# A change to a kernel

A Trainium2 kernel in raw Bass. Each change is traced through the code before it is run; then its result is given, and at the end why.

## The inputs

From the reference program:

~~~python
kernel_name = 'mk_cond_resid_d2_seqx_r4_56b5e0'
_drawn_inputs = setup_inputs
def setup_inputs(seed: int=0):
    np.random.seed(seed)
    _w = jnp.asarray
    def _rec_inputs():
        import jax
        import jax.numpy as jnp
        _rk = jax.random.key(seed)
        x = -0.000125 + 0.9999 * jax.random.normal(jax.random.fold_in(_rk, 1), (128, 64, 512), jnp.float32)
        _lenS = 64 - jax.random.randint(jax.random.fold_in(_rk, 7), (128,), 0, max(1, 64 // 4) + 1, jnp.int32)
        _lenS2 = 64 - jax.random.randint(jax.random.fold_in(_rk, 8), (128,), 0, max(1, 64 // 4) + 1, jnp.int32)
        cond_2048 = 0.000782532 + 0.100527 * jax.random.normal(jax.random.fold_in(_rk, 11), (128, 512), jnp.float32)
        return (x, cond_2048)
    x, cond_2048 = _rec_inputs()
    def _L0_cond_setup():
        import jax, jax.numpy as jnp
        import numpy as np
        key = jax.random.key(seed)
        k1, k2, k3 = jax.random.split(key, 3)
        B, L, D, K = (4, 1024, 512, 4)
        x = jax.random.normal(k1, (B, L, D), dtype=jnp.float32)
        w = jax.random.normal(k2, (K, 1, D), dtype=jnp.float32) * 0.1
        b = jax.random.normal(k3, (D,), dtype=jnp.float32) * 0.1
        return {'x': x, 'w': w, 'b': b}
    _L0_cond_all = _L0_cond_setup()
    _L0_cond_in = {k: v for k, v in _L0_cond_all.items() if k in ('b',)}
    del _L0_cond_all
    def _L1_cond_setup():
        import jax, jax.numpy as jnp
        import numpy as np
        B, T, D = (16, 128, 512)
        key = jax.random.key(seed)
        k0, k1, k2, k3 = jax.random.split(key, 4)
        scale = 1.0 / np.sqrt(D)
        return {'initial_state': jax.random.normal(k0, (B, D), jnp.float32), 'inputs': jax.random.normal(k1, (B, T, D), jnp.float32), 'W_ih': jax.random.normal(k2, (D, 3 * D), jnp.float32) * scale, 'W_hh': jax.random.normal(k3, (D, 3 * D), jnp.float32) * scale, 'b_ih': jnp.zeros((3 * D,), jnp.float32), 'b_hh': jnp.zeros((3 * D,), jnp.float32)}
    _L1_cond_all = _L1_cond_setup()
    _L1_cond_in = {k: v for k, v in _L1_cond_all.items() if k in ('W_ih', 'W_hh', 'b_ih', 'b_hh')}
    del _L1_cond_all
    return {'x': x, 'cond_2048': cond_2048, 'L0_cond_b': _L0_cond_in['b'], 'L1_cond_W_ih': _L1_cond_in['W_ih'], 'L1_cond_W_hh': _L1_cond_in['W_hh'], 'L1_cond_b_ih': _L1_cond_in['b_ih'], 'L1_cond_b_hh': _L1_cond_in['b_hh']}
def setup_inputs(seed=0):
    import zlib
    import numpy as np
    out = dict(_drawn_inputs(seed))
    spreads = {'L1_cond_b_ih': (0.0, 0.1), 'L1_cond_b_hh': (0.0, 0.272)}
    factors = {}
    for name, (base, spread) in spreads.items():
        noise = np.random.default_rng([zlib.crc32(name.encode()), seed]).standard_normal(out[name].shape)
        drawn = base * np.exp(spread * noise) if base else spread * noise
        out[name] = jnp.asarray(drawn.astype(out[name].dtype))
    for name, factor in factors.items():
        out[name] = (out[name] * factor).astype(out[name].dtype)
    return out
~~~

## The kernel

This version passes the check below.

~~~python
from contextlib import ExitStack
import concourse.bass as bass
from concourse import mybir
P = 128
F32 = mybir.dt.float32
F32R = mybir.dt.float32r
ALU = mybir.AluOpType
ACT = mybir.ActivationFunctionType
KW = 4
RING = 4
SLICE = 32
PIECE = 8
BANK = 512
def conv_residual_gru(
    nc: bass.Bass,
    x: bass.AP,
    taps: bass.AP,
    conv_b: bass.AP,
    w_ih: bass.AP,
    w_hh: bass.AP,
    b_ih: bass.AP,
    b_hh: bass.AP,
    out: bass.AP,
):
    B, T, D = x.shape
    K = taps.shape[0]
    NG = w_ih.shape[1]
    assert B == P and 2 * T == P and NG == 3 * D and D == 4 * P == BANK and K >= T and taps.shape[1] == D
    KB = D // P
    CH = D // (2 * P)
    GROUPS = P // SLICE
    PIECES = SLICE // PIECE
    NPIECE = CH * GROUPS * PIECES
    QUAD = 32
    QUADS = P // QUAD
    BPAIRS = BANK // P
    NBANK = CH * P // BPAIRS
    PBANKS = PIECE // BPAIRS
    STRIPS = P // SLICE
    def x_strip(k, q):
        c, g = k // 2, k % 2 * 2 + q // 2
        return c * 2 * P + q % 2 * P + g * SLICE
    R, Z, N = 0, D, 2 * D
    GROUP_BANKS = NBANK // (CH * GROUPS)
    GCOLS = T * 2 * SLICE
    xres = nc.dram_tensor("xres", [2, KB, B, T, 2 * SLICE], F32, kind="Internal").ap()
    top = [2048]
    def place(name, cols, dtype=F32, parts=P):
        t = nc.alloc_sbuf_tensor_at(name, [parts, cols], dtype, offset=top[0])
        top[0] += cols * KW
        return t
    x0_at = top[0]
    x_sb = [place(f"x_sb{c}", B * P) for c in range(CH)]
    x1_at = x0_at + B * P * KW
    toep1_at = top[0]
    top[0] += T * P * KW
    diag_at = top[0]
    diag = [place(f"diag{n}", PIECE * P) for n in range(2)]
    conv_bias = place("conv_bias", D)
    ident = place("ident", P + T)
    window_at = top[0]
    window = place("window", P + T, F32R)
    in_matrix = place("in_matrix", T)
    taps_at = top[0]
    taps_hi, taps_lo = (place(n, CH * P, F32R) for n in ("taps_hi", "taps_lo"))
    toep0_at = top[0]
    top[0] = toep1_at
    toep_span = place("toep_span", (toep0_at - toep1_at) // KW + T * P)
    to_toep0 = (toep0_at - toep1_at) // KW
    toep = [toep_span[:, to_toep0:to_toep0 + T * P], toep_span[:, 0:T * P]]
    stage_at = top[0]
    stages = [place("stage0", GCOLS)]
    assert top[0] <= nc.SBUF_PARTITION_SIZE_BYTES - 64
    QUARTER = B // 4
    assert QUARTER * P == GCOLS
    top[0] = x1_at + 3 * GCOLS * KW
    stages.append(place("stage1", GCOLS))
    assert top[0] == toep1_at
    top[0] = x0_at
    kept = place("kept", GROUPS * GCOLS)
    top[0] = x0_at + (GROUPS - 1) * GCOLS * KW
    stages.append(place("stage2", GCOLS))
    STAGE_OF = (0, 1, 0, 2)
    assert top[0] <= x1_at
    top[0] = stage_at
    taps_sb = place("taps_sb", CH * P)
    taps_plus = place("taps_plus", CH * P)
    lag0_row = place("lag0_row", 1)
    top[0] = taps_at
    h = place("h", D)
    assert top[0] <= toep0_at
    top[0] = x0_at
    x_quads = [place(f"x_quads{n}", D) for n in range(RING)]
    xT = place("xT", D)
    bias_ih = place("bias_ih", NG)
    assert top[0] <= x0_at + GCOLS * KW
    top[0] = window_at
    x0_stored = place("x0_stored", D // 2)
    assert top[0] <= taps_at
    top[0] = toep0_at
    raw = [place(f"w_{name}_raw", KB * NG) for name in ("ih", "hh")]
    assert top[0] <= stage_at + GCOLS * KW
    top[0] = x1_at
    hi, lo = [], []
    for name in ("ih", "hh"):
        hi.append(place(f"w_{name}_hi", KB * NG, F32R))
        lo.append(place(f"w_{name}_lo", KB * NG, F32R))
    assert top[0] <= diag_at
    top[0] = diag_at
    hT_hi, hT_lo, xT_hi, xT_lo = (place(n, D, F32R) for n in ("hT_hi", "hT_lo", "xT_hi", "xT_lo"))
    x0_kept = place("x0_kept", D // 2)
    assert top[0] <= diag_at + (2 * PIECE * P + D) * KW
    top[0] = toep0_at
    xt = [place(f"xt{n}", D) for n in range(RING)]
    bias_hh, bias_rz = place("bias_hh", NG), place("bias_rz", N)
    assert top[0] <= toep0_at + KB * NG * KW
    out_t = [place(f"out_t{n}", D) for n in range(RING)]
    pre_r, pre_z, r, z, n_gate = (place(n, D) for n in ("pre_r", "pre_z", "r", "z", "n_gate"))
    new_h, new_x, reset_h, pre_n = (place(n, D) for n in ("new_h", "new_x", "reset_h", "pre_n"))
    h_less_n = place("h_less_n", D)
    assert top[0] <= stage_at + GCOLS * KW
    def stage(g):
        if g >= GROUPS:
            return kept[:, (g - GROUPS) * GCOLS:(g - GROUPS + 1) * GCOLS]
        return stages[STAGE_OF[g]][:, :]
    ctx = ExitStack()
    with ctx:
        bank = [ctx.enter_context(nc.psum_tensor(f"bank{n}", [P, BANK], F32)) for n in range(8)]
        ps_r, ps_z, ps_in, ps_hn, ps_xT, ps_hT = bank[:6]
        def sem(name):
            return ctx.enter_context(nc.semaphore(name))
        taps_loaded = sem("taps_loaded")
        lag0_row_set = sem("lag0_row_set")
        taps_plus_ready = sem("taps_plus_ready")
        taps_hi_ready = sem("taps_hi_ready")
        taps_lo_ready = sem("taps_lo_ready")
        window_ready = sem("window_ready")
        in_matrix_set = sem("in_matrix_set")
        x_loaded = [sem(f"x_loaded{c}") for c in range(CH)]
        shift_done = sem("shift_done")
        toep_even_ready = sem("toep_even_ready")
        toep_odd_ready = sem("toep_odd_ready")
        bias_loaded = sem("bias_loaded")
        diag_zeroed = sem("diag_zeroed")
        ident_set = sem("ident_set")
        diag_ready = sem("diag_ready")
        conv_done = sem("conv_done")
        stage_ready = sem("stage_ready")
        xres_stored = [sem(f"xres_stored{g}") for g in range(CH * GROUPS)]
        group1_stored = [sem(f"group1_stored{n}") for n in range(2)]
        early_stored = sem("early_stored")
        raw_loaded = [sem(f"raw_loaded_{name}") for name in ("ih", "hh")]
        w_hi_ready = sem("w_hi_ready")
        w_lo_ready = sem("w_lo_ready")
        h0_loaded = sem("h0_loaded")
        x0_stored_loaded = sem("x0_stored_loaded")
        x0_kept_ready = sem("x0_kept_ready")
        bias_ih_loaded = sem("bias_ih_loaded")
        bias_hh_loaded = sem("bias_hh_loaded")
        bias_rz_ready = sem("bias_rz_ready")
        xt_loaded = [sem(f"xt_loaded{n}") for n in range(RING)]
        x_quads_loaded = [sem(f"x_quads_loaded{n}") for n in range(RING)]
        xT0_done = sem("xT0_done")
        xT_ready = sem("xT_ready")
        xT_hi_ready = sem("xT_hi_ready")
        xT_lo_ready = sem("xT_lo_ready")
        hT_done = sem("hT_done")
        hT_hi_ready = sem("hT_hi_ready")
        hT_lo_ready = sem("hT_lo_ready")
        gi_done = sem("gi_done")
        gh_r_done = sem("gh_r_done")
        gh_n_done = sem("gh_n_done")
        gh_z_done = sem("gh_z_done")
        new_x_ready = sem("new_x_ready")
        pre_r_ready = sem("pre_r_ready")
        r_ready = sem("r_ready")
        new_h_ready = sem("new_h_ready")
        reset_h_ready = sem("reset_h_ready")
        pre_n_ready = sem("pre_n_ready")
        n_ready = sem("n_ready")
        h_less_n_ready = sem("h_less_n_ready")
        pre_z_ready = sem("pre_z_ready")
        z_ready = sem("z_ready")
        z_part_ready = sem("z_part_ready")
        h_ready = sem("h_ready")
        out_ready = sem("out_ready")
        out_stored = [sem(f"out_stored{n}") for n in range(RING)]
        ROUNDS = T // RING
        assert T % RING == 0 and ROUNDS >= 3
        def rounds(eng, first, body):
            if first:
                for u in range(RING):
                    body(0, u)
            with eng.Fori(1 if first else 0, ROUNDS - 1) as i:
                for u in range(RING):
                    body(i, u)
            for u in range(RING):
                body(ROUNDS - 1, u)
        def last(i, u):
            return not isinstance(i, bass.RuntimeValue) and i == ROUNDS - 1 and u == RING - 1
        def split_order(which):
            parts = [(k, g) for k in range(KB) for g in (R, Z, N)] if which == 0 else \
                    [(k, g) for g in (R, N, Z) for k in range(KB)]
            return [slice(k * NG + g, k * NG + g + D) for k, g in parts]
        block = ctx.enter_context(nc.Block())
        def to_toeplitz(copy, u):
            first = toep_span[:, u * P:(u + 1) * P]
            both = bass.AP(first.tensor, first.offset, [first.ap[0], [to_toep0, CH], [1, P]])
            return copy(both, bank[u % 8][:, 0:CH * P].rearrange("p (c i) -> p c i", c=CH), in_matrix[:, u:u + 1])
        def load_taps(eng, half):
            for_both = taps[K - T:K, :].rearrange("s (c h i) -> s h c i", c=CH, h=2)[:, half]
            eng.dma_start(taps_sb[half * T:(half + 1) * T, :].rearrange("s (c i) -> s c i", c=CH),
                          for_both).then_inc(taps_loaded, 16)
        @block.sync
        def _(sp):
            def load_x(c, b0, b1):
                for half in range(2):
                    ch = (2 * c + half) * P
                    sp.dma_start(
                        x_sb[c][half * T:(half + 1) * T, b0 * P:b1 * P].rearrange("s (b i) -> s b i", i=P),
                        x[b0:b1, :, ch:ch + P].rearrange("b s i -> s b i"),
                    ).then_inc(x_loaded[c], 16)
            def store_group(g):
                sp.wait_ge(stage_ready, (g + 1) * GROUP_BANKS)
                sp.dma_start(xres[g % 2, g // 2].rearrange("b u e -> b (u e)"), stage(g)).then_inc(xres_stored[g], 16)
            def store_times(g, u0, u1, done):
                columns = slice(u0 * 2 * SLICE, u1 * 2 * SLICE)
                sp.dma_start(xres[g % 2, g // 2, :, u0:u1, :].rearrange("b u e -> b (u e)"),
                             stage(g)[:, columns]).then_inc(done, 16)
            load_taps(sp, 0)
            load_x(0, 0, B)
            load_x(1, 0, 3 * QUARTER)
            store_group(0)
            sp.wait_ge(stage_ready, 2 * GROUP_BANKS)
            for n in range(2):
                store_times(1, n * T // 2, (n + 1) * T // 2, group1_stored[n])
            for n in range(2):
                sp.wait_ge(group1_stored[n], 16)
                load_x(1, 3 * QUARTER + n * QUARTER // 2, 3 * QUARTER + (n + 1) * QUARTER // 2)
            store_group(2)
            store_group(3)
            sp.wait_ge(diag_ready, NPIECE // CH)
            sp.wait_ge(xres_stored[2], 16)
            def load_weights(which, w):
                for k in range(KB):
                    for q in range(STRIPS):
                        row = k * P + q * SLICE if which else x_strip(k, q)
                        sp.dma_start(raw[which][q * SLICE:(q + 1) * SLICE, k * NG:(k + 1) * NG],
                                     w[row:row + SLICE, :]).then_inc(raw_loaded[which], 16)
            load_weights(0, w_ih)
            def load_xt(u, back):
                for g in range(2):
                    sp.dma_start(
                        xt[u][:, :].rearrange("b (k g e) -> b g k e", k=KB, g=2)[:, g],
                        xres[g, :, :, bass.ds(back, 1), :].rearrange("k b o e -> b k (o e)"),
                    ).then_inc(xt_loaded[u], 16)
            def load_x_quads(u, back):
                for q in range(QUADS):
                    g, e = q // 2, q % 2 * SLICE
                    sp.dma_start(
                        x_quads[u][q * QUAD:(q + 1) * QUAD, :].rearrange("p (w a) -> p w a", a=SLICE),
                        xres[g, :, :, bass.ds(back, 1), e:e + SLICE].rearrange("k (Q p) o a -> p (k Q) (o a)", Q=QUADS),
                    ).then_inc(x_quads_loaded[u], 16)
            sp.dma_start(h[:, :], taps).then_inc(h0_loaded, 16)
            sp.wait_ge(xres_stored[3], 16)
            for g in range(2):
                sp.dma_start(x0_stored[:, :].rearrange("b (k g e) -> b g k e", g=2, e=2 * SLICE)[:, g],
                             xres[g, 0:KB // CH, :, T - 1, :].rearrange("k b e -> b k e")).then_inc(x0_stored_loaded, 16)
            store_group(GROUPS)
            load_weights(1, w_hh)
            sp.wait_ge(xres_stored[GROUPS], 16)
            sp.wait_ge(x0_kept_ready, 1)
            sp.dma_start(bias_ih[:, :], b_ih.partition_broadcast(P)).then_inc(bias_ih_loaded, 16)
            late_groups = range(GROUPS + 1, CH * GROUPS)
            sp.wait_ge(stage_ready, NBANK)
            for g in late_groups:
                store_times(g, T - RING, T, early_stored)
            sp.wait_ge(early_stored, 16 * len(late_groups))
            load_x_quads(1, T - 2)
            sp.wait_ge(w_lo_ready, KB * 3)
            sp.dma_start(bias_hh[:, :], b_hh.partition_broadcast(P)).then_inc(bias_hh_loaded, 16)
            load_xt(0, T - 1)
            load_x_quads(2, T - 3)
            load_xt(1, T - 2)
            load_x_quads(3, T - 4)
            for t in (2, 3):
                load_xt(t, T - 1 - t)
            for g in late_groups:
                store_times(g, 0, T - RING, xres_stored[g])
            for g in late_groups:
                sp.wait_ge(xres_stored[g], 16)
            def step(i, u):
                sp.wait_ge(out_ready, i * RING + u + 1)
                t = i * RING + u
                sp.dma_start(out[:, bass.ds(t, 1), :].rearrange("b o d -> b (o d)"),
                             out_t[u][:, :]).then_inc(out_stored[u], 16)
                if isinstance(i, bass.RuntimeValue) or i < ROUNDS - 1:
                    load_xt(u, T - 1 - RING - u - i * RING)
                    load_x_quads(u, T - 1 - RING - u - i * RING)
            rounds(sp, False, step)
            for u in range(RING):
                sp.wait_ge(out_stored[u], 16 * ROUNDS)
        @block.gpsimd
        def _(pool):
            def ones_where(out, base, pattern):
                return nc.gpsimd.affine_select(out=out, in_=out, compare_op=ALU.not_equal, fill=1.0, base=base,
                                               pattern=pattern, channel_multiplier=1)
            nc.gpsimd.memset(lag0_row[:, :], 0.0).then_inc(lag0_row_set, 1)
            for n in range(2):
                pool.wait_ge(lag0_row_set, n + 1)
                ones_where(lag0_row[:, :], 1 - (n + 1) * T, [[0, 1]]).then_inc(lag0_row_set, 1)
            nc.gpsimd.memset(ident[:, :], 0.0).then_inc(ident_set, 1)
            pool.wait_ge(ident_set, 1)
            ones_where(ident[:, :], 0, [[-1, P + T]]).then_inc(ident_set, 1)
            nc.gpsimd.memset(in_matrix[:, :], 1.0).then_inc(in_matrix_set, 1)
            pool.wait_ge(in_matrix_set, 1)
            nc.gpsimd.affine_select(out=in_matrix[0:T, :], in_=in_matrix[0:T, :], compare_op=ALU.is_ge, fill=0.0,
                                    base=T - 1, pattern=[[-1, T]], channel_multiplier=-1).then_inc(in_matrix_set, 1)
            pool.wait_ge(in_matrix_set, 2)
            for n in range(2):
                nc.gpsimd.memset(diag[n][:, :], 0.0).then_inc(diag_zeroed, 1)
            pool.wait_ge(bias_ih_loaded, 16)
            pool.wait_ge(bias_hh_loaded, 16)
            nc.gpsimd.tensor_tensor(bias_rz[:, :], bias_ih[:, 0:N], bias_hh[:, 0:N], ALU.add).then_inc(bias_rz_ready, 1)
        @block.scalar
        def _(act):
            load_taps(act, 1)
            act.dma_start(conv_bias[:, :], conv_b.partition_broadcast(P)).then_inc(bias_loaded, 16)
            act.wait_ge(ident_set, 2)
            nc.scalar.activation(window[:, :], ident[:, :], ACT.Copy).then_inc(window_ready, 1)
            act.wait_ge(taps_plus_ready, CH)
            nc.scalar.activation(taps_hi[:, :], taps_plus[:, :], ACT.Copy).then_inc(taps_hi_ready, 1)
            act.wait_ge(in_matrix_set, 2)
            for u in range(0, T, 2):
                act.wait_ge(shift_done, u + 1)
                to_toeplitz(lambda o, i, m: nc.scalar.activation(o, i, ACT.Identity, scale=m),
                            u).then_inc(toep_even_ready, 1)
            act.wait_ge(diag_zeroed, 2)
            for p in range(NPIECE):
                c, i0 = p // (NPIECE // CH), p % (NPIECE // CH) * PIECE
                if p == 0:
                    act.wait_ge(toep_even_ready, T // 2)
                    act.wait_ge(toep_odd_ready, T // 2)
                if p >= 2:
                    act.wait_ge(conv_done, (p - 1) * PBANKS)
                for half in range(2):
                    rows = slice(half * T, (half + 1) * T)
                    m = nc.scalar.activation(
                        diag[p % 2][rows, :].rearrange("s (i h u) -> s i h u", i=PIECE, h=2)[:, :, half, :],
                        toep[c][rows].rearrange("s (u i) -> s i u", u=T)[:, i0:i0 + PIECE, :], ACT.Copy)
                m.then_inc(diag_ready, 1)
            act.wait_ge(conv_done, NBANK)
            for which in range(2):
                act.wait_ge(raw_loaded[which], 16 * KB * STRIPS)
                for n, cols in enumerate(split_order(which)):
                    nc.scalar.activation(hi[which][:, cols], raw[which][:, cols], ACT.Copy).then_inc(w_hi_ready, 1)
                    if which == 0 and n == 2:
                        act.wait_ge(xT0_done, 1)
                        nc.scalar.activation(xT_hi[:, :], ps_xT[:, :], ACT.Copy).then_inc(xT_hi_ready, 1)
                        act.wait_ge(hT_done, 1)
                        nc.scalar.activation(hT_hi[:, :], ps_hT[:, :], ACT.Copy).then_inc(hT_hi_ready, 1)
            def step(i, u):
                t = i * RING + u
                act.wait_ge(pre_r_ready, t + 1)
                nc.scalar.activation(r[:, :], pre_r[:, :], ACT.Sigmoid).then_inc(r_ready, 1)
                if not last(i, u):
                    act.wait_ge(xT_ready, t + 1)
                    nc.scalar.activation(xT_hi[:, :], xT[:, :], ACT.Copy).then_inc(xT_hi_ready, 1)
                act.wait_ge(pre_n_ready, t + 1)
                nc.scalar.activation(n_gate[:, :], pre_n[:, :], ACT.Tanh).then_inc(n_ready, 1)
                act.wait_ge(pre_z_ready, t + 1)
                nc.scalar.activation(z[:, :], pre_z[:, :], ACT.Sigmoid).then_inc(z_ready, 1)
                if not last(i, u):
                    act.wait_ge(hT_done, t + 2)
                    nc.scalar.activation(hT_hi[:, :], ps_hT[:, :], ACT.Copy).then_inc(hT_hi_ready, 1)
            rounds(act, False, step)
        @block.vector
        def _(dve):
            dve.wait_ge(taps_loaded, 16 * 2)
            dve.wait_ge(lag0_row_set, 3)
            for c in range(CH):
                nc.vector.tensor_scalar(taps_plus[:, (1 - c) * P:(2 - c) * P], taps_sb[:, c * P:(c + 1) * P],
                                        lag0_row[:, 0:1], None, ALU.add).then_inc(taps_plus_ready, 1)
            dve.wait_ge(taps_hi_ready, 1)
            nc.vector.tensor_tensor(taps_lo[:, :], taps_plus[:, :], taps_hi[:, :].bitcast(F32),
                                    ALU.subtract).then_inc(taps_lo_ready, 1)
            dve.wait_ge(in_matrix_set, 2)
            for u in range(1, T, 2):
                dve.wait_ge(shift_done, u + 1)
                to_toeplitz(lambda o, i, m: nc.vector.tensor_scalar(o, i, m, None, ALU.mult),
                            u).then_inc(toep_odd_ready, 1)
            dve.wait_ge(bias_loaded, 16)
            def low_part(lo_out, full, hi_in, hi_ready, lo_ready, count):
                dve.wait_ge(hi_ready, count)
                nc.vector.tensor_tensor(lo_out[:, :], full[:, :], hi_in[:, :].bitcast(F32),
                                        ALU.subtract).then_inc(lo_ready, 1)
            for m in range(NBANK):
                g, i0 = m // GROUP_BANKS, m % GROUP_BANKS * BPAIRS
                c = g // GROUPS
                dve.wait_ge(conv_done, m + 1)
                if i0 == 0 and g == 2:
                    dve.wait_ge(xres_stored[0], 16)
                if i0 == 0 and g == GROUPS - 1:
                    dve.wait_ge(conv_done, (g + 1) * GROUP_BANKS)
                if i0 == 0 and g == CH * GROUPS - 1:
                    dve.wait_ge(xres_stored[GROUPS - 1], 16)
                i1 = (g % GROUPS) * SLICE + i0
                bias = conv_bias[:, c * 2 * P:(c + 1) * 2 * P].rearrange("b (h i) -> b i h", h=2)
                nc.vector.tensor_tensor(
                    stage(g).rearrange("b (u h i) -> b i h u", h=2, i=SLICE)[:, i0:i0 + BPAIRS],
                    bank[m % 8][:, :].rearrange("b (i h u) -> b i h u", i=BPAIRS, h=2),
                    bias[:, i1:i1 + BPAIRS, :].unsqueeze(3).to_broadcast([P, BPAIRS, 2, T]),
                    ALU.add,
                ).then_inc(stage_ready, 1)
            dve.wait_ge(stage_ready, NBANK)
            nc.vector.tensor_copy(
                x0_kept[:, :].rearrange("b (g e) -> b g e", g=GROUPS),
                kept[:, :].rearrange("b (g u e) -> b g u e", g=GROUPS, u=T)[:, :, T - 1, :],
            ).then_inc(x0_kept_ready, 1)
            for which in range(2):
                for n, cols in enumerate(split_order(which)):
                    dve.wait_ge(w_hi_ready, which * KB * 3 + n + 1)
                    nc.vector.tensor_tensor(lo[which][:, cols], raw[which][:, cols], hi[which][:, cols].bitcast(F32),
                                            ALU.subtract).then_inc(w_lo_ready, 1)
                    if which == 0 and n == 2:
                        low_part(xT_lo, ps_xT, xT_hi, xT_hi_ready, xT_lo_ready, 1)
                    if which == 0 and n == 5:
                        low_part(hT_lo, ps_hT, hT_hi, hT_hi_ready, hT_lo_ready, 1)
            def step(i, u):
                t = i * RING + u
                dve.wait_ge(gi_done, t + 1)
                nc.vector.tensor_tensor(new_x[:, :], ps_in[:, :], bias_ih[:, N:NG], ALU.add).then_inc(new_x_ready, 1)
                if not last(i, u):
                    nxt = (u + 1) % RING
                    dve.wait_ge(x_quads_loaded[nxt], 16 * QUADS * (i + 1))
                    dve.wait_ge(xT_lo_ready, t + 1)
                    nc.vector.transpose(xT[:, :], x_quads[nxt][:, :]).then_inc(xT_ready, 1)
                if not isinstance(i, bass.RuntimeValue) and i == 0 and u == 0:
                    dve.wait_ge(bias_rz_ready, 1)
                dve.wait_ge(gh_r_done, t + 1)
                nc.vector.tensor_tensor(pre_r[:, :], ps_r[:, :], bias_rz[:, R:R + D], ALU.add).then_inc(pre_r_ready, 1)
                if not last(i, u):
                    low_part(xT_lo, xT, xT_hi, xT_hi_ready, xT_lo_ready, t + 2)
                dve.wait_ge(gh_n_done, t + 1)
                nc.vector.tensor_tensor(new_h[:, :], ps_hn[:, :], bias_hh[:, N:NG], ALU.add).then_inc(new_h_ready, 1)
                dve.wait_ge(new_h_ready, t + 1)
                dve.wait_ge(r_ready, t + 1)
                nc.vector.tensor_tensor(reset_h[:, :], new_h[:, :], r[:, :], ALU.mult).then_inc(reset_h_ready, 1)
                dve.wait_ge(reset_h_ready, t + 1)
                nc.vector.tensor_tensor(pre_n[:, :], reset_h[:, :], new_x[:, :], ALU.add).then_inc(pre_n_ready, 1)
                dve.wait_ge(n_ready, t + 1)
                nc.vector.tensor_tensor(h_less_n[:, :], h[:, :], n_gate[:, :],
                                        ALU.subtract).then_inc(h_less_n_ready, 1)
                dve.wait_ge(gh_z_done, t + 1)
                nc.vector.tensor_tensor(pre_z[:, :], ps_z[:, :], bias_rz[:, Z:Z + D], ALU.add).then_inc(pre_z_ready, 1)
                dve.wait_ge(h_less_n_ready, t + 1)
                dve.wait_ge(z_ready, t + 1)
                nc.vector.tensor_tensor(h_less_n[:, :], z[:, :], h_less_n[:, :], ALU.mult).then_inc(z_part_ready, 1)
                dve.wait_ge(z_part_ready, t + 1)
                nc.vector.tensor_tensor(h[:, :], n_gate[:, :], h_less_n[:, :], ALU.add).then_inc(h_ready, 1)
                dve.wait_ge(h_ready, t + 1)
                dve.wait_ge(xt_loaded[u], 32 * (i + 1))
                if isinstance(i, bass.RuntimeValue) or i > 0:
                    dve.wait_ge(out_stored[u], 16 * i)
                for c in range(CH):
                    m = nc.vector.tensor_tensor(
                        out_t[u][:, c * 2 * P:(c + 1) * 2 * P].rearrange("b (h g i) -> b h g i", h=2, g=GROUPS),
                        xt[u][:, c * 2 * P:(c + 1) * 2 * P].rearrange("b (g h i) -> b h g i", h=2, g=GROUPS),
                        h[:, c * 2 * P:(c + 1) * 2 * P].rearrange("b (h g i) -> b h g i", h=2, g=GROUPS),
                        ALU.add)
                m.then_inc(out_ready, 1)
                if not last(i, u):
                    low_part(hT_lo, ps_hT, hT_hi, hT_hi_ready, hT_lo_ready, t + 2)
            dve.wait_ge(h0_loaded, 16)
            dve.wait_ge(bias_ih_loaded, 16)
            dve.wait_ge(w_lo_ready, 2 * KB * 3)
            rounds(dve, True, step)
        @block.tensor
        def _(pe):
            pe.wait_ge(window_ready, 1)
            pe.wait_ge(taps_lo_ready, 1)
            for u in range(T):
                if u >= 8:
                    pe.wait_ge(toep_odd_ready if u % 2 else toep_even_ready, (u - 8) // 2 + 1)
                for part in (taps_hi, taps_lo):
                    mm = nc.tensor.matmul(bank[u % 8][:, 0:CH * P], window[:, u:u + P], part[:, :],
                                          start=part is taps_hi, stop=part is taps_lo)
                mm.then_inc(shift_done, 1)
            pe.wait_ge(toep_even_ready, T // 2)
            pe.wait_ge(toep_odd_ready, T // 2)
            for p in range(NPIECE):
                c, i0 = p // (NPIECE // CH), p % (NPIECE // CH) * PIECE
                if i0 == 0:
                    pe.wait_ge(x_loaded[c], 16 * 2 * (3 if c else 1))
                pe.wait_ge(diag_ready, p + 1)
                for j in range(PIECE):
                    m = (p * PIECE + j) // BPAIRS
                    if j % BPAIRS == 0 and m >= 8:
                        pe.wait_ge(stage_ready, m - 7)
                    mm = nc.tensor.matmul(
                        bank[m % 8][:, j % BPAIRS * P:(j % BPAIRS + 1) * P],
                        x_sb[c][:, :].rearrange("s (b i) -> s i b", b=B)[:, i0 + j, :],
                        diag[p % 2][:, j * P:(j + 1) * P], start=True, stop=True)
                    if j % BPAIRS == BPAIRS - 1:
                        mm.then_inc(conv_done, 1)
            def transpose(psum, done, block_of):
                for k in range(KB):
                    mm = nc.tensor.transpose(psum[:, k * P:(k + 1) * P], block_of(k), ident[:, 0:P])
                mm.then_inc(done, 1)
            def h_block(k):
                return h[:, k * P:(k + 1) * P]
            def block_product(psum, part_hi, part_lo, which, gate, k, start, stop):
                rows = slice(k * P, (k + 1) * P)
                cols = slice(k * NG + gate, k * NG + gate + D)
                for n, (a, w) in enumerate(((part_hi, hi), (part_hi, lo), (part_lo, hi))):
                    mm = nc.tensor.matmul(psum[:, :], a[:, rows], w[which][:, cols],
                                          start=start and n == 0, stop=stop and n == 2)
                return mm
            def product(psum, part_hi, part_lo, which, gate, start, stop):
                for k in range(KB):
                    mm = block_product(psum, part_hi, part_lo, which, gate, k,
                                       start and k == 0, stop and k == KB - 1)
                return mm
            def x_product(psum, gate, stop):
                return product(psum, xT_hi, xT_lo, 0, gate, True, stop)
            def h_product(psum, gate, start):
                return product(psum, hT_hi, hT_lo, 1, gate, start, True)
            pe.wait_ge(ident_set, 2)
            pe.wait_ge(h0_loaded, 16)
            pe.wait_ge(stage_ready, NBANK - 2)
            transpose(ps_hT, hT_done, h_block)
            pe.wait_ge(stage_ready, NBANK)
            pe.wait_ge(x0_stored_loaded, 32)
            pe.wait_ge(x0_kept_ready, 1)
            transpose(ps_xT, xT0_done,
                      lambda k: (x0_stored, x0_kept)[k // 2][:, k % 2 * P:(k % 2 + 1) * P])
            pe.wait_ge(xT_lo_ready, 1)
            for k in range(KB):
                pe.wait_ge(w_lo_ready, 3 * (k + 1))
                for psum, gate, stop in ((ps_r, R, False), (ps_z, Z, False), (ps_in, N, True)):
                    mm = block_product(psum, xT_hi, xT_lo, 0, gate, k, k == 0, stop and k == KB - 1)
            mm.then_inc(gi_done, 1)
            def weights_ready(i, u, gate):
                if not isinstance(i, bass.RuntimeValue) and i == 0 and u == 0:
                    pe.wait_ge(w_lo_ready, KB * (3 + (R, N, Z).index(gate) + 1))
            def step(i, u):
                t = i * RING + u
                pe.wait_ge(hT_lo_ready, t + 1)
                weights_ready(i, u, R)
                h_product(ps_r, R, False).then_inc(gh_r_done, 1)
                weights_ready(i, u, N)
                h_product(ps_hn, N, True).then_inc(gh_n_done, 1)
                weights_ready(i, u, Z)
                h_product(ps_z, Z, False).then_inc(gh_z_done, 1)
                if not last(i, u):
                    pe.wait_ge(xT_lo_ready, t + 2)
                    pe.wait_ge(pre_r_ready, t + 1)
                    x_product(ps_r, R, False)
                    pe.wait_ge(new_x_ready, t + 1)
                    x_product(ps_in, N, True)
                    pe.wait_ge(h_ready, t + 1)
                    transpose(ps_hT, hT_done, h_block)
                    pe.wait_ge(pre_z_ready, t + 1)
                    x_product(ps_z, Z, False).then_inc(gi_done, 1)
            rounds(pe, True, step)
_INS = ["x", "cond_2048", "L0_cond_b", "L1_cond_W_ih", "L1_cond_W_hh", "L1_cond_b_ih", "L1_cond_b_hh"]
_OUTS = [((128, 64, 512), "float32")]
def kernel(**inputs):
    import numpy as _np
    import concourse.bacc as _bacc
    from concourse import mybir as _mybir
    from concourse.bass_utils import run_bass_kernel_spmd as _run
    nc = _bacc.Bacc("TRN2", target_bir_lowering=False, num_devices=1, dynamic_dma_scratch_size=1024)
    arrays, args = {}, []
    for name in _INS:
        a = _np.ascontiguousarray(inputs[name])
        arrays[f"in_{name}_dram"] = a
        args.append(nc.dram_tensor(f"in_{name}_dram", a.shape, _mybir.dt.from_np(a.dtype), kind="ExternalInput").ap())
    for i, (shape, dtype) in enumerate(_OUTS):
        dt = _mybir.dt.from_np(_np.dtype(dtype))
        args.append(nc.dram_tensor(f"out_{i}_dram", shape, dt, kind="ExternalOutput").ap())
    conv_residual_gru(nc, *args)
    r = _run(nc, [arrays], core_ids=[0])
    return r.results[0]["out_0_dram"]
~~~

## The check

Each version is built for the chip and then run in the instruction-level simulator with its race detector on. The run must end, and the outputs must be finite and agree with the reference within bounds. A version can fail by a data race, a semaphore race, a deadlock, NaN or inf, wrong values, a read of memory that it has not written, or a refusal by the build. The simulator fills memory that was never written with NaN and refuses most reads of bytes that still belong to an earlier tile.

## Change 1, to the kernel above

~~~diff
--- before.py
+++ after.py
@@ -90,7 +90,8 @@
     h = place("h", D)
     assert top[0] <= toep0_at
     top[0] = x0_at
-    x_quads = [place(f"x_quads{n}", D) for n in range(RING)]
+    x_quads1 = place("x_quads1", D)
+    bias_hh = place("bias_hh", NG)
     xT = place("xT", D)
     bias_ih = place("bias_ih", NG)
     assert top[0] <= x0_at + GCOLS * KW
@@ -112,7 +113,9 @@
     assert top[0] <= diag_at + (2 * PIECE * P + D) * KW
     top[0] = toep0_at
     xt = [place(f"xt{n}", D) for n in range(RING)]
-    bias_hh, bias_rz = place("bias_hh", NG), place("bias_rz", N)
+    x_quads0, x_quads2, x_quads3 = (place(f"x_quads{n}", D) for n in (0, 2, 3))
+    x_quads = [x_quads0, x_quads1, x_quads2, x_quads3]
+    bias_rz = place("bias_rz", N)
     assert top[0] <= toep0_at + KB * NG * KW
     out_t = [place(f"out_t{n}", D) for n in range(RING)]
     pre_r, pre_z, r, z, n_gate = (place(n, D) for n in ("pre_r", "pre_z", "r", "z", "n_gate"))
@@ -152,6 +155,7 @@
         raw_loaded = [sem(f"raw_loaded_{name}") for name in ("ih", "hh")]
         w_hi_ready = sem("w_hi_ready")
         w_lo_ready = sem("w_lo_ready")
+        w_lo_pool_ready = sem("w_lo_pool_ready")
         h0_loaded = sem("h0_loaded")
         x0_stored_loaded = sem("x0_stored_loaded")
         x0_kept_ready = sem("x0_kept_ready")
@@ -161,6 +165,8 @@
         xt_loaded = [sem(f"xt_loaded{n}") for n in range(RING)]
         x_quads_loaded = [sem(f"x_quads_loaded{n}") for n in range(RING)]
         xT0_done = sem("xT0_done")
+        xT0_hi_ready = sem("xT0_hi_ready")
+        xT0_lo_ready = sem("xT0_lo_ready")
         xT_ready = sem("xT_ready")
         xT_hi_ready = sem("xT_hi_ready")
         xT_lo_ready = sem("xT_lo_ready")
@@ -187,21 +193,33 @@
         out_stored = [sem(f"out_stored{n}") for n in range(RING)]
         ROUNDS = T // RING
         assert T % RING == 0 and ROUNDS >= 3
-        def rounds(eng, first, body):
-            if first:
+        def rounds(eng, peel_first, body):
+            if peel_first:
                 for u in range(RING):
                     body(0, u)
-            with eng.Fori(1 if first else 0, ROUNDS - 1) as i:
+            with eng.Fori(1 if peel_first else 0, ROUNDS - 1) as i:
                 for u in range(RING):
                     body(i, u)
             for u in range(RING):
                 body(ROUNDS - 1, u)
+        def first(i, u):
+            return not isinstance(i, bass.RuntimeValue) and i == 0 and u == 0
         def last(i, u):
             return not isinstance(i, bass.RuntimeValue) and i == ROUNDS - 1 and u == RING - 1
         def split_order(which):
             parts = [(k, g) for k in range(KB) for g in (R, Z, N)] if which == 0 else \
                     [(k, g) for g in (R, N, Z) for k in range(KB)]
-            return [slice(k * NG + g, k * NG + g + D) for k, g in parts]
+            return [(k, g, slice(k * NG + g, k * NG + g + D)) for k, g in parts]
+        def on_pool(which, k, g):
+            return (k > 0 and g == N) if which == 0 else (k >= 2 and g == Z)
+        def number(which, k, g):
+            parts = [(w, kk, gg) for w in range(which + 1) for kk, gg, _ in split_order(w)]
+            parts = parts[:parts.index((which, k, g)) + 1]
+            return sum(on_pool(*part) == on_pool(which, k, g) for part in parts)
+        LOW_DVE, LOW_POOL = number(1, 1, Z), number(1, KB - 1, Z)
+        def low_weights(eng, which, cols):
+            return eng.tensor_tensor(lo[which][:, cols], raw[which][:, cols],
+                                     hi[which][:, cols].bitcast(F32), ALU.subtract)
         block = ctx.enter_context(nc.Block())
         def to_toeplitz(copy, u):
             first = toep_span[:, u * P:(u + 1) * P]
@@ -211,6 +229,11 @@
             for_both = taps[K - T:K, :].rearrange("s (c h i) -> s h c i", c=CH, h=2)[:, half]
             eng.dma_start(taps_sb[half * T:(half + 1) * T, :].rearrange("s (c i) -> s c i", c=CH),
                           for_both).then_inc(taps_loaded, 16)
+        def store_times(eng, g, u0, u1, done):
+            columns = slice(u0 * 2 * SLICE, u1 * 2 * SLICE)
+            eng.dma_start(xres[g % 2, g // 2, :, u0:u1, :].rearrange("b u e -> b (u e)"),
+                         stage(g)[:, columns]).then_inc(done, 16)
+        late_groups = range(GROUPS + 1, CH * GROUPS)
         @block.sync
         def _(sp):
             def load_x(c, b0, b1):
@@ -223,17 +246,13 @@
             def store_group(g):
                 sp.wait_ge(stage_ready, (g + 1) * GROUP_BANKS)
                 sp.dma_start(xres[g % 2, g // 2].rearrange("b u e -> b (u e)"), stage(g)).then_inc(xres_stored[g], 16)
-            def store_times(g, u0, u1, done):
-                columns = slice(u0 * 2 * SLICE, u1 * 2 * SLICE)
-                sp.dma_start(xres[g % 2, g // 2, :, u0:u1, :].rearrange("b u e -> b (u e)"),
-                             stage(g)[:, columns]).then_inc(done, 16)
             load_taps(sp, 0)
             load_x(0, 0, B)
             load_x(1, 0, 3 * QUARTER)
             store_group(0)
             sp.wait_ge(stage_ready, 2 * GROUP_BANKS)
             for n in range(2):
-                store_times(1, n * T // 2, (n + 1) * T // 2, group1_stored[n])
+                store_times(sp, 1, n * T // 2, (n + 1) * T // 2, group1_stored[n])
             for n in range(2):
                 sp.wait_ge(group1_stored[n], 16)
                 load_x(1, 3 * QUARTER + n * QUARTER // 2, 3 * QUARTER + (n + 1) * QUARTER // 2)
@@ -270,15 +289,12 @@
             load_weights(1, w_hh)
             sp.wait_ge(xres_stored[GROUPS], 16)
             sp.wait_ge(x0_kept_ready, 1)
-            sp.dma_start(bias_ih[:, :], b_ih.partition_broadcast(P)).then_inc(bias_ih_loaded, 16)
-            late_groups = range(GROUPS + 1, CH * GROUPS)
-            sp.wait_ge(stage_ready, NBANK)
-            for g in late_groups:
-                store_times(g, T - RING, T, early_stored)
             sp.wait_ge(early_stored, 16 * len(late_groups))
             load_x_quads(1, T - 2)
-            sp.wait_ge(w_lo_ready, KB * 3)
+            sp.dma_start(bias_ih[:, :], b_ih.partition_broadcast(P)).then_inc(bias_ih_loaded, 16)
             sp.dma_start(bias_hh[:, :], b_hh.partition_broadcast(P)).then_inc(bias_hh_loaded, 16)
+            sp.wait_ge(w_lo_ready, number(0, KB - 1, Z))
+            sp.wait_ge(w_lo_pool_ready, number(0, KB - 1, N))
             load_xt(0, T - 1)
             load_x_quads(2, T - 3)
             load_xt(1, T - 2)
@@ -286,7 +302,7 @@
             for t in (2, 3):
                 load_xt(t, T - 1 - t)
             for g in late_groups:
-                store_times(g, 0, T - RING, xres_stored[g])
+                store_times(sp, g, 0, T - RING, xres_stored[g])
             for g in late_groups:
                 sp.wait_ge(xres_stored[g], 16)
             def step(i, u):
@@ -319,8 +335,15 @@
             pool.wait_ge(in_matrix_set, 2)
             for n in range(2):
                 nc.gpsimd.memset(diag[n][:, :], 0.0).then_inc(diag_zeroed, 1)
+            for which in range(2):
+                for n, (k, g, cols) in enumerate(split_order(which)):
+                    if on_pool(which, k, g):
+                        pool.wait_ge(w_hi_ready, which * KB * 3 + n + 1)
+                        low_weights(nc.gpsimd, which, cols).then_inc(w_lo_pool_ready, 1)
             pool.wait_ge(bias_ih_loaded, 16)
             pool.wait_ge(bias_hh_loaded, 16)
+            pool.wait_ge(w_lo_pool_ready, LOW_POOL)
+            pool.wait_ge(w_lo_ready, number(0, KB - 1, Z))
             nc.gpsimd.tensor_tensor(bias_rz[:, :], bias_ih[:, 0:N], bias_hh[:, 0:N], ALU.add).then_inc(bias_rz_ready, 1)
         @block.scalar
         def _(act):
@@ -349,14 +372,23 @@
                         diag[p % 2][rows, :].rearrange("s (i h u) -> s i h u", i=PIECE, h=2)[:, :, half, :],
                         toep[c][rows].rearrange("s (u i) -> s i u", u=T)[:, i0:i0 + PIECE, :], ACT.Copy)
                 m.then_inc(diag_ready, 1)
+            def x0_hi(half):
+                cols = slice(half * D // 2, (half + 1) * D // 2)
+                act.wait_ge(xT0_done, half + 1)
+                nc.scalar.activation(xT_hi[:, cols], ps_xT[:, cols], ACT.Copy).then_inc(xT0_hi_ready, 1)
             act.wait_ge(conv_done, NBANK)
+            x0_hi(0)
             for which in range(2):
                 act.wait_ge(raw_loaded[which], 16 * KB * STRIPS)
-                for n, cols in enumerate(split_order(which)):
+                for n, (k, g, cols) in enumerate(split_order(which)):
                     nc.scalar.activation(hi[which][:, cols], raw[which][:, cols], ACT.Copy).then_inc(w_hi_ready, 1)
                     if which == 0 and n == 2:
-                        act.wait_ge(xT0_done, 1)
-                        nc.scalar.activation(xT_hi[:, :], ps_xT[:, :], ACT.Copy).then_inc(xT_hi_ready, 1)
+                        act.wait_ge(stage_ready, NBANK)
+                        for late in late_groups:
+                            store_times(act, late, T - RING, T, early_stored)
+                    if which == 0 and n == 4:
+                        x0_hi(1)
+                    if which == 0 and n == 6:
                         act.wait_ge(hT_done, 1)
                         nc.scalar.activation(hT_hi[:, :], ps_hT[:, :], ACT.Copy).then_inc(hT_hi_ready, 1)
             def step(i, u):
@@ -417,14 +449,20 @@
                 x0_kept[:, :].rearrange("b (g e) -> b g e", g=GROUPS),
                 kept[:, :].rearrange("b (g u e) -> b g u e", g=GROUPS, u=T)[:, :, T - 1, :],
             ).then_inc(x0_kept_ready, 1)
+            def x0_lo(half):
+                cols = slice(half * D // 2, (half + 1) * D // 2)
+                dve.wait_ge(xT0_hi_ready, half + 1)
+                nc.vector.tensor_tensor(xT_lo[:, cols], ps_xT[:, cols], xT_hi[:, cols].bitcast(F32),
+                                        ALU.subtract).then_inc(xT0_lo_ready, 1)
+            x0_lo(0)
             for which in range(2):
-                for n, cols in enumerate(split_order(which)):
-                    dve.wait_ge(w_hi_ready, which * KB * 3 + n + 1)
-                    nc.vector.tensor_tensor(lo[which][:, cols], raw[which][:, cols], hi[which][:, cols].bitcast(F32),
-                                            ALU.subtract).then_inc(w_lo_ready, 1)
-                    if which == 0 and n == 2:
-                        low_part(xT_lo, ps_xT, xT_hi, xT_hi_ready, xT_lo_ready, 1)
-                    if which == 0 and n == 5:
+                for n, (k, g, cols) in enumerate(split_order(which)):
+                    if not on_pool(which, k, g):
+                        dve.wait_ge(w_hi_ready, which * KB * 3 + n + 1)
+                        low_weights(nc.vector, which, cols).then_inc(w_lo_ready, 1)
+                    if which == 0 and n == 4:
+                        x0_lo(1)
+                    if which == 0 and n == 8:
                         low_part(hT_lo, ps_hT, hT_hi, hT_hi_ready, hT_lo_ready, 1)
             def step(i, u):
                 t = i * RING + u
@@ -433,14 +471,15 @@
                 if not last(i, u):
                     nxt = (u + 1) % RING
                     dve.wait_ge(x_quads_loaded[nxt], 16 * QUADS * (i + 1))
-                    dve.wait_ge(xT_lo_ready, t + 1)
+                    if not first(i, u):
+                        dve.wait_ge(xT_lo_ready, t)
                     nc.vector.transpose(xT[:, :], x_quads[nxt][:, :]).then_inc(xT_ready, 1)
-                if not isinstance(i, bass.RuntimeValue) and i == 0 and u == 0:
+                if first(i, u):
                     dve.wait_ge(bias_rz_ready, 1)
                 dve.wait_ge(gh_r_done, t + 1)
                 nc.vector.tensor_tensor(pre_r[:, :], ps_r[:, :], bias_rz[:, R:R + D], ALU.add).then_inc(pre_r_ready, 1)
                 if not last(i, u):
-                    low_part(xT_lo, xT, xT_hi, xT_hi_ready, xT_lo_ready, t + 2)
+                    low_part(xT_lo, xT, xT_hi, xT_hi_ready, xT_lo_ready, t + 1)
                 dve.wait_ge(gh_n_done, t + 1)
                 nc.vector.tensor_tensor(new_h[:, :], ps_hn[:, :], bias_hh[:, N:NG], ALU.add).then_inc(new_h_ready, 1)
                 dve.wait_ge(new_h_ready, t + 1)
@@ -448,11 +487,11 @@
                 nc.vector.tensor_tensor(reset_h[:, :], new_h[:, :], r[:, :], ALU.mult).then_inc(reset_h_ready, 1)
                 dve.wait_ge(reset_h_ready, t + 1)
                 nc.vector.tensor_tensor(pre_n[:, :], reset_h[:, :], new_x[:, :], ALU.add).then_inc(pre_n_ready, 1)
+                dve.wait_ge(gh_z_done, t + 1)
+                nc.vector.tensor_tensor(pre_z[:, :], ps_z[:, :], bias_rz[:, Z:Z + D], ALU.add).then_inc(pre_z_ready, 1)
                 dve.wait_ge(n_ready, t + 1)
                 nc.vector.tensor_tensor(h_less_n[:, :], h[:, :], n_gate[:, :],
                                         ALU.subtract).then_inc(h_less_n_ready, 1)
-                dve.wait_ge(gh_z_done, t + 1)
-                nc.vector.tensor_tensor(pre_z[:, :], ps_z[:, :], bias_rz[:, Z:Z + D], ALU.add).then_inc(pre_z_ready, 1)
                 dve.wait_ge(h_less_n_ready, t + 1)
                 dve.wait_ge(z_ready, t + 1)
                 nc.vector.tensor_tensor(h_less_n[:, :], z[:, :], h_less_n[:, :], ALU.mult).then_inc(z_part_ready, 1)
@@ -473,7 +512,8 @@
                     low_part(hT_lo, ps_hT, hT_hi, hT_hi_ready, hT_lo_ready, t + 2)
             dve.wait_ge(h0_loaded, 16)
             dve.wait_ge(bias_ih_loaded, 16)
-            dve.wait_ge(w_lo_ready, 2 * KB * 3)
+            dve.wait_ge(w_lo_ready, LOW_DVE)
+            dve.wait_ge(w_lo_pool_ready, LOW_POOL)
             rounds(dve, True, step)
         @block.tensor
         def _(pe):
@@ -525,24 +565,33 @@
                 return product(psum, xT_hi, xT_lo, 0, gate, True, stop)
             def h_product(psum, gate, start):
                 return product(psum, hT_hi, hT_lo, 1, gate, start, True)
+            def low_weights_ready(which, k, gate):
+                pe.wait_ge(w_lo_pool_ready if on_pool(which, k, gate) else w_lo_ready, number(which, k, gate))
+            def transpose_x0(half, x0):
+                for k in range(KB // 2):
+                    col = (half * KB // 2 + k) * P
+                    mm = nc.tensor.transpose(ps_xT[:, col:col + P], x0[:, k * P:(k + 1) * P], ident[:, 0:P])
+                mm.then_inc(xT0_done, 1)
             pe.wait_ge(ident_set, 2)
+            pe.wait_ge(x0_stored_loaded, 32)
+            pe.wait_ge(stage_ready, NBANK - 3)
+            transpose_x0(0, x0_stored)
             pe.wait_ge(h0_loaded, 16)
             pe.wait_ge(stage_ready, NBANK - 2)
             transpose(ps_hT, hT_done, h_block)
+            pe.wait_ge(x0_kept_ready, 1)
+            transpose_x0(1, x0_kept)
             pe.wait_ge(stage_ready, NBANK)
-            pe.wait_ge(x0_stored_loaded, 32)
-            pe.wait_ge(x0_kept_ready, 1)
-            transpose(ps_xT, xT0_done,
-                      lambda k: (x0_stored, x0_kept)[k // 2][:, k % 2 * P:(k % 2 + 1) * P])
-            pe.wait_ge(xT_lo_ready, 1)
             for k in range(KB):
-                pe.wait_ge(w_lo_ready, 3 * (k + 1))
+                pe.wait_ge(xT0_lo_ready, k // 2 + 1)
                 for psum, gate, stop in ((ps_r, R, False), (ps_z, Z, False), (ps_in, N, True)):
+                    low_weights_ready(0, k, gate)
                     mm = block_product(psum, xT_hi, xT_lo, 0, gate, k, k == 0, stop and k == KB - 1)
             mm.then_inc(gi_done, 1)
             def weights_ready(i, u, gate):
-                if not isinstance(i, bass.RuntimeValue) and i == 0 and u == 0:
-                    pe.wait_ge(w_lo_ready, KB * (3 + (R, N, Z).index(gate) + 1))
+                if first(i, u):
+                    for k in range(KB):
+                        low_weights_ready(1, k, gate)
             def step(i, u):
                 t = i * RING + u
                 pe.wait_ge(hT_lo_ready, t + 1)
@@ -553,7 +602,7 @@
                 weights_ready(i, u, Z)
                 h_product(ps_z, Z, False).then_inc(gh_z_done, 1)
                 if not last(i, u):
-                    pe.wait_ge(xT_lo_ready, t + 2)
+                    pe.wait_ge(xT_lo_ready, t + 1)
                     pe.wait_ge(pre_r_ready, t + 1)
                     x_product(ps_r, R, False)
                     pe.wait_ge(new_x_ready, t + 1)
~~~

### Trace

1. Hunks in order.
- Placement at `x0_at`: `x_quads1`, `bias_hh`, `xT`, `bias_ih`. Placement at `toep0_at`: `xt`, `x_quads0/2/3`, `bias_rz`.
- New semaphores `w_lo_pool_ready`, `xT0_hi_ready`, `xT0_lo_ready`.
- Helpers `first`, `on_pool`, `number`, `low_weights`; `store_times` takes an engine.
- SP: early stores removed, bias loads reordered, two low-weight waits placed before `load_xt(0, ...)`.
- Pool: five low-weight subtractions, two waits before `bias_rz`.
- ACT: `x0_hi(half)` reads half of `ps_xT`; early stores issued here; the `hT_hi` copy moves to n == 6.
- DVE: `x0_lo(half)` reads half of `ps_xT`; `xT_lo_ready` counts drop by one; `pre_z` moves up.
- PE: `transpose_x0` in two halves into `ps_xT`; per-part weight waits.

2. Space. At `x0_at`: 512 + 1536 + 512 + 1536 = 4096 columns, equal to GCOLS = 64·64 = 4096, as before. At `toep0_at`: 2048 + 1536 + 1024 = 4608 columns, within KB·NG = 6144. The later tiles add 4·512 + 10·512 = 7168, total 11776, within 8192 + 4096 = 12288. The asserts hold.

3. Counts. Pool takes, for which = 0, (1,N), (2,N), (3,N) at n = 5, 8, 11, and for which = 1, (2,Z), (3,Z) at n = 10, 11. LOW_POOL = 5. DVE takes 9 + 10, so LOW_DVE = `number(1, 1, Z)` = 19. `number(0, 3, Z)` = 9 and `number(0, 3, N)` = 3. Every count is reached by the increments written.

4. First PE write to `ps_xT`. `ps_r, ps_z, ps_in, ps_hn, ps_xT, ps_hT = bank[:6]` puts `ps_xT` in bank 4 and `ps_hT` in bank 5. NBANK = 2·128/4 = 64. The last conv use of bank 4 is m = 60, whose DVE read brings `stage_ready` to 61 = NBANK − 3. `pe.wait_ge(stage_ready, NBANK - 3)` covers it. Bank 5 has m = 61, count 62, covered by `NBANK - 2`. Banks 0 to 2 are written after `stage_ready` = 64.

5. The two halves of bank 4. `ps_xT` is [128, 512] fp32, one 2 KiB bank on all four quadrants.
- `transpose_x0(0, x0_stored)`: col = 0, 128; writes columns 0:256; `xT0_done` = 1.
- ACT `x0_hi(0)`: `act.wait_ge(xT0_done, half + 1)`, then reads `ps_xT[:, 0:256]`; `xT0_hi_ready` = 1.
- DVE: the `x0_kept` copy increments `x0_kept_ready`; the next DVE instruction is `x0_lo(0)`, which waits `xT0_hi_ready` ≥ 1 and reads `ps_xT[:, 0:256]`.
- PE: `pe.wait_ge(x0_kept_ready, 1)`, then `transpose_x0(1, x0_kept)`: col = 256, 384; writes columns 256:512.

6. Is the second PE write ordered against ACT's read of half 0? PE's waits between the two transposes are `h0_loaded`, `stage_ready` ≥ 62 and `x0_kept_ready` ≥ 1. None is `xT0_hi_ready`. Through DVE: `x0_kept_ready` follows `dve.wait_ge(stage_ready, NBANK)`, and the first wait on `xT0_hi_ready` comes after the copy. So nothing carries ACT's completion to PE. ACT reads as soon as `xT0_done` = 1, perhaps two conv evacuations before `x0_kept_ready`, so it may finish earlier in time, but no semaphore says so.

7. Is it ordered against DVE's read in `x0_lo(0)`? PE first waits on `xT0_lo_ready` inside the `for k in range(KB)` loop, after `transpose_x0(1, ...)`. DVE waits on `xT0_done` only through `xT0_hi_ready` = 1, which stands for `xT0_done` = 1 and not 2. The completion of the `x0_kept` copy releases both the PE transposes and, with `xT0_hi_ready` most likely already 1, the DVE subtraction. The two start together: PE writes columns 256:512 while DVE reads columns 0:256 of bank 4.

8. Do disjoint columns save it? The Trainium skill, page "PSUM — Partial Sum Buffer", states that two engines on one bank and quadrant at once raise a collision error even on disjoint columns, and that the guard goes by bank and quadrant, not by address. All 128 partitions take part on both sides. This is a PSUM bank conflict that nothing orders. The removed code avoided it: all four transposes finished before `xT0_done` = 1 released any reader.

9. A further pair on bank 4. ACT `x0_hi(1)` at n == 4 reads columns 256:512 after `xT0_done` = 2. DVE's `x0_lo(0)` read is not waited on by ACT: `stage_ready` ≥ 64 at n == 2 precedes it on DVE. The same page counts a ScalarE read against a VectorE read as a collision. In time they lie several copies apart, so this one ranks below step 7.

10. Early stores on ACT. `act.wait_ge(stage_ready, NBANK)` precedes them, and SP waits `early_stored` ≥ 48 with three DMAs on it, the full count. `xT_hi` overlays `diag`, which is free after `act.wait_ge(conv_done, NBANK)`.

11. Writes at `x0_at`. `x_quads1`, `bias_ih` and `bias_hh` overlay group 4 of `kept`. Its readers are `store_group(GROUPS)` and the `x0_kept` copy, closed by `sp.wait_ge(xres_stored[GROUPS], 16)` and `sp.wait_ge(x0_kept_ready, 1)`.

12. Writes over `raw[0]` (columns 0:6144). SP's loads wait for 9 DVE and 3 Pool subtractions, each after its `w_hi_ready`, so all twelve ACT and low-part reads are done. `bias_rz` (3584:4608) waits for 5 and 9. `out_t` and the gate tiles reach into `raw[1]`; DVE waits 19 and 5 first, and ACT's `r` follows `pre_r_ready`. The Pool operands are all in SBUF; whether a `float32r` output is accepted on GpSimd, the Trainium skill does not say.

13. Loop counts. `xT_hi_ready` no longer has a prologue increment, so step t brings it to t + 1, matching `low_part(..., t + 1)`. At t = 0 DVE brings `xT_lo_ready` to 1 and PE waits 1; at t = 30 the transpose waits 30 and PE 31; t = 63 skips both. `x_quads_loaded[0]` at u = 3, i = 0 needs 64, supplied by SP's step 0 after `out_ready` = 1. The moved `pre_z` write follows `z_ready` ≥ t from the step before, so the earlier sigmoid has read it.

14. Deadlock. ACT's n == 4 needs `xT0_done` = 2, which needs only `x0_kept_ready`. ACT's n == 6 needs `hT_done` = 1, issued before that. Pool's waits on `w_hi_ready` depend on ACT only, and SP's bias loads precede its waits on Pool. No cycle forms.

15. Weighing. Space, counts and SBUF reuse close. The missing order on bank 4 is in the code on every schedule: `transpose_x0(1, x0_kept)` against `x0_lo(0)`, released by the same event, and against `x0_hi(0)`. It is met before the recurrence starts. A build refusal of the GpSimd `float32r` write would come earlier but is not supported by a stated rule. The remaining doubt is whether the detector tracks PSUM by bank; the columns are disjoint, so tracking by bytes alone would let the run pass. The forecast is a data race, as a PSUM bank conflict on bank 4.

Verdict before the run: it fails with a data race (chance of passing: 22 in 100).

### Result

The version failed with a data race.

~~~text
PsumBankConflict: PSUM bank conflict (core 0): PE WRITE(bank4) and the earlier Activation READ(bank4) both use PSUM bank 4, partitions 0-31, and nothing orders them: the earlier instruction is Activation instruction #101 and engine PE is only synchronized with Activation instructions through #100.
Prior Instruction I-568 : ACT Activation wait:S[xT0_done]>=1 out=[dt.float32r@xT_hi_81_set:[[512, 128], [1, 256]]] in=[dt.float32@bank4_set:[[512, 128], [1, 256]], 0, 1, 0] func=ActivationFunctionType.Copy  update:S[xT0_hi_ready]++1
Current Instruction I-1901 :  PE Matmult wait:S[x0_kept_ready]>=1 out=[dt.float32@bank4_set+256:[[512, 128], [1, 128]]] in=[dt.float32@ident_54_set:[[192, 128], [1, 128]], dt.float32@x0_kept_83_set:[[256, 128], [1, 128]]] start_tensor_calc=True stop_tensor_calc=True is_transpose=True tile_size=(128, 128) tile_position=(0, 0) 
~~~

## Trying a fix

Step 6 found this: Activation #101 (I-568) is `x0_hi(0)` reading `bank4`; PE I-1901 is `transpose_x0(1, x0_kept)`, released by `x0_kept_ready` alone. Waiting for `xT0_lo_ready` ≥ 1 before it also orders the pairs of steps 7 and 9, which waiting for `xT0_hi_ready` would not.

~~~diff
--- before.py
+++ after.py
@@ -581,4 +581,5 @@
             transpose(ps_hT, hT_done, h_block)
             pe.wait_ge(x0_kept_ready, 1)
+            pe.wait_ge(xT0_lo_ready, 1)
             transpose_x0(1, x0_kept)
             pe.wait_ge(stage_ready, NBANK)
~~~

The first `xT0_lo_ready` increment follows ACT's read and DVE's read of half 0, so PE's second write follows both; `x0_hi(1)` then follows through `xT0_done` = 2. No cycle forms: `x0_lo(0)` needs only `x0_hi(0)`, the first transposes and finished convolutions. No count or space total changes. The risk left is a later race that this one hid, in the moved stores or the overlaid tiles; the counts recounted there close, so a pass is expected. Chance of passing: 85 in 100.

The patched version passed the check.

The pass confirms that the added wait closes the reported race and that no second fault hid behind it in the simulator; it was not run on a chip. It cures the fault and keeps both halves, but gives up the half-1 transposes overlapping half 0's readers. By the code, putting half 1 in another bank, such as `ps_hn`, would keep that. "needs only `x0_hi(0)`" is false: `x0_lo(0)` also queues behind the `x0_kept` copy and DVE's wait for `xres_stored[3]`.

## Why change 1 failed

The rule comes from the Trainium skill, page "PSUM — Partial Sum Buffer": accesses by two engines must be kept apart by bank and quadrant, whichever columns they touch. Before the change one `xT0_done` increment, after all four transposes, released the first reader. The fault could show on a chip: an overlap in time raises a collision error, and colliding readers mostly get wrong data.

The trace in hindsight. Steps 5, 6 and 8 decided it: step 6 names the reported pair. Steps 7 and 15 put the DVE read in `x0_lo(0)` first; the message reports the ACT pair. In the patched version the pairs of steps 7 and 9 are ordered too, the latter through `xT0_done` = 2. Step 14 errs in one word: `xT0_done` = 2 does not need only `x0_kept_ready`, since PE also waits on `ident_set`, `x0_stored_loaded`, `h0_loaded` and `stage_ready` first. Its conclusion that no cycle forms stands. The results settle the doubts of steps 12 and 15: the detector tracks PSUM by bank and partitions, and the build accepts the GpSimd `float32r` write.

To carry over. When a PSUM result is split so that one part is read while TensorE still writes another, check which bank and quadrant each part lies in, and where they share both, look for a chain of waits that orders each reader against the later write, with the read either before that write or after it. Disjoint columns in one bank and quadrant do not separate two engines.
